# First raw-Bass version of the fused MoE layer and tanh recurrence: chunked three-stage pipeline over four engines with hand-placed semaphores

A Trainium2 kernel in raw Bass, reviewed for correctness before it was run.

## The reference

~~~python
import numpy as np
import jax
import jax.numpy as jnp
def _softmax(x, axis=-1):
    return jax.nn.softmax(x, axis=axis)
def _gelu(x):
    return jax.nn.gelu(x, approximate=True)
def _silu(x):
    return jax.nn.silu(x)
def _sigmoid(x):
    return jax.nn.sigmoid(x)
def _layernorm(x, axis=-1, eps=1e-05):
    m = jnp.mean(x, axis=axis, keepdims=True)
    v = jnp.var(x, axis=axis, keepdims=True)
    return (x - m) / jnp.sqrt(v + eps)
def _scatter_add(tgt, idx, src, axis=0):
    return tgt.at[idx].add(src)
def _segment_sum(src, seg, n):
    return jax.ops.segment_sum(src, seg, n)
kernel_name = 'mk_cond_resid_d2_seqx_r4_d364fd'
def setup_inputs(seed: int=0):
    np.random.seed(seed)
    _w = jnp.asarray
    def _rec_inputs():
        import jax
        import jax.numpy as jnp
        _rk = jax.random.key(seed)
        x = -0.0002928 + 1 * jax.random.normal(jax.random.fold_in(_rk, 1), (32, 256, 256), jnp.float32)
        _lenS = 256 - jax.random.randint(jax.random.fold_in(_rk, 7), (32,), 0, max(1, 256 // 4) + 1, jnp.int32)
        _lenS2 = 256 - jax.random.randint(jax.random.fold_in(_rk, 8), (32,), 0, max(1, 256 // 4) + 1, jnp.int32)
        cond_1024 = 0.000887014 + 1.03683 * jax.random.normal(jax.random.fold_in(_rk, 11), (32, 256), jnp.float32)
        return (x, cond_1024)
    x, cond_1024 = _rec_inputs()
    def _L0_cond_setup():
        import jax, jax.numpy as jnp
        import numpy as np
        TOP_K = 2
        N_EXPERTS = 8
        N_SHARED = 1
        EPS = 1e-09
        key = jax.random.key(seed)
        ks = jax.random.split(key, 10)
        B, T, d = (2, 512, 256)
        h_s, h_r, E = (512, 128, N_EXPERTS)
        return {'x': jax.random.normal(ks[0], (B, T, d), jnp.float32), 't_emb': jax.random.normal(ks[1], (B, d), jnp.float32), 'router_w': jax.random.normal(ks[2], (E, d), jnp.float32) * 0.01, 'router_t_w': jax.random.normal(ks[3], (E, d), jnp.float32) * 0.01, 'router_bias': jnp.zeros((E,), jnp.float32), 'sw1': jax.random.normal(ks[4], (h_s, d), jnp.float32) * 0.02, 'sw3': jax.random.normal(ks[5], (h_s, d), jnp.float32) * 0.02, 'sw2': jax.random.normal(ks[6], (d, h_s), jnp.float32) * 0.02, 'rw1': jax.random.normal(ks[7], (E, h_r, d), jnp.float32) * 0.02, 'rw2': jax.random.normal(ks[8], (E, d, h_r), jnp.float32) * 0.02}
    _L0_cond_all = _L0_cond_setup()
    _L0_cond_in = {k: v for k, v in _L0_cond_all.items() if k in ('router_w', 'router_t_w', 'router_bias', 'sw1', 'sw3', 'sw2', 'rw1', 'rw2')}
    del _L0_cond_all
    def _L1_cond_setup():
        import jax, jax.numpy as jnp
        import numpy as np
        N, T, D, H = (64, 128, 256, 256)
        key = jax.random.key(seed)
        k1, k2, k3, k4 = jax.random.split(key, 4)
        x = jax.random.normal(k1, (N, T, D), dtype=jnp.float32)
        h0 = jax.random.normal(k2, (N, H), dtype=jnp.float32)
        Wx = jax.random.normal(k3, (D, H), dtype=jnp.float32) / np.sqrt(D)
        Wh = jax.random.normal(k4, (H, H), dtype=jnp.float32) / np.sqrt(H)
        b = jnp.zeros((H,), dtype=jnp.float32)
        return {'x': x, 'h0': h0, 'Wx': Wx, 'Wh': Wh, 'b': b}
    _L1_cond_all = _L1_cond_setup()
    _L1_cond_in = {k: v for k, v in _L1_cond_all.items() if k in ('Wx', 'Wh', 'b')}
    del _L1_cond_all
    return {'x': x, 'cond_1024': cond_1024, 'L0_cond_router_w': _L0_cond_in['router_w'], 'L0_cond_router_t_w': _L0_cond_in['router_t_w'], 'L0_cond_router_bias': _L0_cond_in['router_bias'], 'L0_cond_sw1': _L0_cond_in['sw1'], 'L0_cond_sw3': _L0_cond_in['sw3'], 'L0_cond_sw2': _L0_cond_in['sw2'], 'L0_cond_rw1': _L0_cond_in['rw1'], 'L0_cond_rw2': _L0_cond_in['rw2'], 'L1_cond_Wx': _L1_cond_in['Wx'], 'L1_cond_Wh': _L1_cond_in['Wh'], 'L1_cond_b': _L1_cond_in['b']}
def reference(x, cond_1024, L0_cond_router_w, L0_cond_router_t_w, L0_cond_router_bias, L0_cond_sw1, L0_cond_sw3, L0_cond_sw2, L0_cond_rw1, L0_cond_rw2, L1_cond_Wx, L1_cond_Wh, L1_cond_b):
    import jax
    import jax.numpy as jnp
    def _L0_cond_ref(x, t_emb, router_w, router_t_w, router_bias, sw1, sw3, sw2, rw1, rw2):
        import jax, jax.numpy as jnp
        import numpy as np
        TOP_K = 2
        N_EXPERTS = 8
        N_SHARED = 1
        EPS = 1e-09
        B, T, C = x.shape
        N = B * T
        x_flat = x.reshape(N, C)
        shared_out = jnp.einsum('nh,dh->nd', jax.nn.silu(x_flat @ sw1.T) * (x_flat @ sw3.T), sw2)
        t_bias = t_emb @ router_t_w.T
        t_bias_flat = jnp.broadcast_to(t_bias[:, None, :], (B, T, N_EXPERTS)).reshape(N, N_EXPERTS)
        s = jax.nn.sigmoid((x_flat @ router_w.T + t_bias_flat).astype(jnp.float32))
        sel_scores = s + router_bias
        _, topk_idx = jax.lax.top_k(sel_scores, TOP_K)
        s_sel = jnp.take_along_axis(s, topk_idx, axis=1)
        denom = jnp.sum(s_sel, axis=1, keepdims=True)
        gates = jnp.where(denom > EPS, s_sel / (denom + EPS), 1.0 / TOP_K).astype(x.dtype)
        combine = jnp.sum(gates[:, :, None] * jax.nn.one_hot(topk_idx, N_EXPERTS, dtype=x.dtype), axis=1)
        H = jax.nn.gelu(jnp.einsum('nd,ehd->enh', x_flat, rw1), approximate=False)
        O = jnp.einsum('enh,edh->end', H, rw2)
        routed_out = jnp.einsum('end,ne->nd', O, combine)
        out = (shared_out + routed_out) / (N_SHARED + TOP_K)
        return out.reshape(B, T, C)
    def _L1_cond_ref(x, h0, Wx, Wh, b):
        import jax, jax.numpy as jnp
        import numpy as np
        N, T, D, H = (64, 128, 256, 256)
        xW = jnp.einsum('ntd,dh->nth', x, Wx) + b
        xW_t = jnp.swapaxes(xW, 0, 1)
        def step(prev_h, xw):
            next_h = jnp.tanh(prev_h @ Wh + xw)
            return (next_h, next_h)
        _, h_t = jax.lax.scan(step, h0, xW_t)
        return jnp.swapaxes(h_t, 0, 1)
    x = x + _L0_cond_ref(x, cond_1024, L0_cond_router_w, L0_cond_router_t_w, L0_cond_router_bias, L0_cond_sw1, L0_cond_sw3, L0_cond_sw2, L0_cond_rw1, L0_cond_rw2)
    x = x + _L1_cond_ref(x, cond_1024, L1_cond_Wx, L1_cond_Wh, L1_cond_b)
    return x
_drawn_inputs = setup_inputs
def setup_inputs(seed=0):
    import zlib
    import numpy as np
    out = dict(_drawn_inputs(seed))
    spreads = {'L0_cond_router_bias': (0.0, 0.757), 'L1_cond_b': (0.0, 0.687)}
    factors = {'L0_cond_router_w': 8.0,
     'L0_cond_router_t_w': 8.0,
     'L0_cond_sw1': 6.719,
     'L0_cond_sw3': 6.653,
     'L0_cond_sw2': 6.626,
     'L0_cond_rw1': 5.898,
     'L0_cond_rw2': 5.776}
    for name, (base, spread) in spreads.items():
        noise = np.random.default_rng([zlib.crc32(name.encode()), seed]).standard_normal(out[name].shape)
        drawn = base * np.exp(spread * noise) if base else spread * noise
        out[name] = jnp.asarray(drawn.astype(out[name].dtype))
    for name, factor in factors.items():
        out[name] = (out[name] * factor).astype(out[name].dtype)
    return out
~~~

## The kernel

A first version; none has passed the check yet.

The kernel cuts time into 16 chunks of 512 tokens. It software-pipelines the expert layer of chunk c, the end of that layer plus the start of the recurrence for chunk c-1, and the end of the recurrence for chunk c-2. Large matmuls use a hi/lo float32r split in three passes, while the router and the recurrent matmuls stay in fp32. Each recurrent step accumulates onto the input projection already in PSUM, and semaphores are counted per half of the state so that PE and ScalarE overlap tightly.

~~~python
from contextlib import ExitStack
import concourse.bass as bass
from concourse import mybir
F32 = mybir.dt.float32
F32R = mybir.dt.float32r
ALU = mybir.AluOpType
ACT = mybir.ActivationFunctionType
AX = mybir.AxisListType
P = 128
BATCH, TIME, DIM = 32, 256, 256
EXPERTS = 8
HIDDEN_SHARED = 512
STEPS = 16
TOK = STEPS * BATCH
CHUNKS = TIME // STEPS
KT = DIM // P
SHARED = HIDDEN_SHARED // P
BLOCKS = SHARED + EXPERTS
TILES = 2 * SHARED + EXPERTS
HALF = STEPS // 2
TT = TOK // P
LAG = 4
EPS = 1e-9
RING = [0, 1, 2] * 5 + [1]
W1, W3, W2, R1, R2, WX = 0, 1024, 2048, 3072, 5120, 7168
W_COLS = 7680
GROUPS = [(W1, W3), (W3, W2), (W2, R1), (R1, R2), (R2, WX), (WX, W_COLS)]
WH, COND, RW, RT, BH, RB, RANK = 0, 512, 768, 784, 800, 802, 810
S_COLS = 818
DOWN = {0: [(10, (0, 1), 1)], 1: [(11, (0, 1), 1)],
        4: [(0, (0,), 0)], 5: [(0, (1,), 0)], 6: [(1, (0,), 0)], 7: [(1, (1,), 0)],
        8: [(2, (0, 1), 0)], 9: [(3, (0, 1), 0)],
        **{10 + e: [(4 + e, (0, 1), 0)] for e in range(6)}}
ROUTER_OPS = 24
def moe_rnn(nc, x_in, w_in, s_in, scratch, out):
    with ExitStack() as ctx:
        def sb(name, shape, dt=F32):
            return ctx.enter_context(nc.sbuf_tensor(name, shape, dt))
        def pb(name, shape):
            return ctx.enter_context(nc.psum_tensor(name, shape, F32))
        def sem(name):
            return ctx.enter_context(nc.semaphore(name))
        w_raw = sb("w_raw", [P, W_COLS])
        w_hi = sb("w_hi", [P, W_COLS], F32R)
        w_lo = sb("w_lo", [P, W_COLS], F32R)
        small = sb("small", [P, S_COLS])
        x = [sb(f"x{p}", [P, KT, TOK]) for p in range(2)]
        x_hi = [sb(f"x_hi{p}", [P, KT, TOK], F32R) for p in range(2)]
        x_lo = [sb(f"x_lo{p}", [P, KT, TOK], F32R) for p in range(2)]
        x1 = [sb(f"x1_{p}", [P, KT, TOK]) for p in range(2)]
        x1_hi = sb("x1_hi", [P, KT, TOK], F32R)
        x1_lo = sb("x1_lo", [P, KT, TOK], F32R)
        h = [sb(f"h{p}", [P, KT, TOK]) for p in range(2)]
        gate_bc = [sb(f"gate_bc{p}", [P, 4, TT, EXPERTS, 32]) for p in range(2)]
        g = [sb(f"g{i}", [P, TOK]) for i in range(2)]
        u = sb("u", [P, TOK])
        hs = [sb(f"hs{i}", [P, TOK]) for i in range(2)]
        hs_hi = [sb(f"hs_hi{i}", [P, TOK], F32R) for i in range(3)]
        hs_lo = [sb(f"hs_lo{i}", [P, TOK], F32R) for i in range(3)]
        t_bias = sb("t_bias", [P, EXPERTS])
        logit = sb("logit", [P, TT, EXPERTS])
        score = sb("score", [P, TT, EXPERTS])
        sel = sb("sel", [P, TT, EXPERTS])
        hit = sb("hit", [P, TT, EXPERTS])
        first = sb("first", [P, TT, EXPERTS])
        second = sb("second", [P, TT, EXPERTS])
        top = sb("top", [P, TT])
        den = sb("den", [P, TT])
        inv = sb("inv", [P, TT])
        big = sb("big", [P, TT])
        comb = sb("comb", [P, TT, EXPERTS])
        comb_t = [sb(f"comb_t{p}", [P, 32]) for p in range(2)]
        up = [pb(f"up{i}", [P, TOK]) for i in range(3)]
        acc = [pb(f"acc{m}", [P, TOK]) for m in range(KT)]
        rec = [pb(f"rec{i}", [P, KT, HALF * BATCH]) for i in range(2)]
        route = pb("route", [P, 512])
        small_loaded = sem("small_loaded")
        w_loaded = [sem(f"w_loaded{i}") for i in range(len(GROUPS))]
        x_loaded = [sem(f"x_loaded{p}") for p in range(2)]
        comb_stored = sem("comb_stored")
        gate_loaded = [sem(f"gate_loaded{p}") for p in range(2)]
        out_stored = [sem(f"out_stored{p}") for p in range(2)]
        w_hi_done = sem("w_hi_done")
        w_lo_done = sem("w_lo_done")
        x_hi_done = sem("x_hi_done")
        x_lo_done = sem("x_lo_done")
        t_bias_done = sem("t_bias_done")
        t_bias_copied = sem("t_bias_copied")
        route_done = sem("route_done")
        logit_done = sem("logit_done")
        score_done = sem("score_done")
        router_step = sem("router_step")
        up_done = sem("up_done")
        down_done = sem("down_done")
        act_done = sem("act_done")
        u_done = sem("u_done")
        hs_done = sem("hs_done")
        hi_done = sem("hi_done")
        lo_done = sem("lo_done")
        x1_done = sem("x1_done")
        x1_hi_done = sem("x1_hi_done")
        x1_lo_done = sem("x1_lo_done")
        wx_done = sem("wx_done")
        rec_done = sem("rec_done")
        h_done = sem("h_done")
        out_done = sem("out_done")
        block = ctx.enter_context(nc.Block())
        def schedule(eng, prologue, body):
            prologue()
            body(0, 0, new=True, one=False, two=False, nxt=True)
            body(1, 1, new=True, one=True, two=False, nxt=True)
            with eng.Fori(1, CHUNKS // 2 - 1) as pair:
                for par in range(2):
                    body(pair * 2 + par, par, new=True, one=True, two=True, nxt=True)
            body(CHUNKS - 2, 0, new=True, one=True, two=True, nxt=True)
            body(CHUNKS - 1, 1, new=True, one=True, two=True, nxt=False)
            body(CHUNKS, 0, new=False, one=True, two=True, nxt=False)
            body(CHUNKS + 1, 1, new=False, one=False, two=True, nxt=False)
        def known(c, n):
            return isinstance(c, int) and c == n
        def below(c, n):
            return isinstance(c, int) and c < n
        def nth(c, par):
            return c * 8 + (16 - 8 * par)
        @block.sync
        def _(sp):
            def load_x(c, par):
                sp.dma_start(x[par][:, :, :], x_in[bass.ts(c, P), :].rearrange("p (k n) -> p k n", k=KT)
                             ).then_inc(x_loaded[par], 16)
            def load_w(n):
                a, b = GROUPS[n]
                sp.dma_start(w_raw[:, a:b], w_in[:, a:b]).then_inc(w_loaded[n], 16)
            def gates(c, par):
                sp.wait_ge(router_step, c * ROUTER_OPS + ROUTER_OPS)
                if not below(c, 2):
                    sp.wait_ge(gate_loaded[par], nth(c - 2, par))
                rows = scratch[par * P:(par + 1) * P, :]
                sp.dma_start(rows, comb_t[par][:, :]).then_inc(comb_stored, 16)
                sp.wait_ge(comb_stored, c * 16 + 16)
                if not below(c, 2):
                    sp.wait_ge(hs_done, c * BLOCKS - BLOCKS)
                flat = rows.rearrange("(o p) j -> o (p j)", o=1)
                sp.dma_start(gate_bc[par][:, :, :, :, :].rearrange("p q t e j -> p (q t e j)"),
                             flat.broadcast_to([P, P * 32])).then_inc(gate_loaded[par], 16)
            def prologue():
                load_x(0, 0)
                load_w(0)
                load_w(1)
                load_x(1, 1)
                for n in range(2, len(GROUPS)):
                    load_w(n)
            def body(c, par, new, one, two, nxt):
                if known(c, 0):
                    gates(0, 0)
                if nxt and not known(c, 0):
                    sp.wait_ge(x1_done, c * KT)
                    load_x(c + 1, 1 - par)
                if two:
                    sp.wait_ge(out_done, c - 1)
                    sp.dma_start(out[bass.ts(c - 2, P), :].rearrange("p (k n) -> p k n", k=KT),
                                 x1[par][:, :, :]).then_inc(out_stored[par], 16)
                if nxt:
                    gates(c + 1, 1 - par)
            schedule(sp, prologue, body)
            for par in range(2):
                sp.wait_ge(out_stored[par], 16 * (CHUNKS // 2))
        @block.tensor
        def _(pe):
            def three(dst, col, hi, lo, start, stop, inc=None):
                wh, wl = w_hi[:, col:col + P], w_lo[:, col:col + P]
                pe.matmul(dst, wh, hi, start=start, stop=False, skip_group_check=True)
                pe.matmul(dst, wh, lo, start=False, stop=False, skip_group_check=True)
                mm = pe.matmul(dst, wl, hi, start=False, stop=stop, skip_group_check=True)
                if inc is not None:
                    mm.then_inc(inc, 1)
            def router(c, par):
                if not known(c, 0):
                    pe.wait_ge(logit_done, c)
                for t in range(TT):
                    for k in range(KT):
                        mm = pe.matmul(route[:, t * EXPERTS:(t + 1) * EXPERTS],
                                       x[par][:, k, t * P:(t + 1) * P],
                                       small[:, RW + k * EXPERTS:RW + (k + 1) * EXPERTS],
                                       start=(k == 0), stop=(k == KT - 1))
                mm.then_inc(route_done, 1)
            def recur(q, r, par):
                col = (r % HALF) * BATCH
                for k in range(KT):
                    if r:
                        prev = h[par][:, k, (r - 1) * BATCH:r * BATCH]
                    elif known(q, 0):
                        prev = small[:, COND + k * P:COND + k * P + BATCH]
                    else:
                        prev = h[1 - par][:, k, TOK - BATCH:TOK]
                    if r or not known(q, 0):
                        pe.wait_ge(h_done, q * (KT * STEPS) + (KT * (r - 1) + k + 1))
                    for m in range(KT):
                        mm = pe.matmul(rec[r // HALF][:, m, col:col + BATCH],
                                       small[:, WH + k * DIM + m * P:WH + k * DIM + (m + 1) * P],
                                       prev, start=False, stop=(k == KT - 1), skip_group_check=True)
                        if k == KT - 1:
                            mm.then_inc(rec_done, 1)
            def input_part(q, half):
                n0 = half * HALF * BATCH
                for k in range(KT):
                    if half == 0:
                        pe.wait_ge(x1_lo_done, q * KT + (k + 1))
                    for m in range(KT):
                        last = k == KT - 1 and m == KT - 1
                        three(rec[half][:, m, :], WX + k * DIM + m * P,
                              x1_hi[:, k, n0:n0 + HALF * BATCH], x1_lo[:, k, n0:n0 + HALF * BATCH],
                              k == 0 and m == 0, False, wx_done if last else None)
            def up_tile(c, i, par):
                back, prev = 0, i - 1
                while RING[prev % TILES] != RING[i]:
                    prev -= 1
                if prev < 0:
                    back, prev = 1, prev + TILES
                if not (known(c, 0) and back):
                    if prev >= 2 * SHARED:
                        pe.wait_ge(act_done, c * BLOCKS + (prev - SHARED + 1 - back * BLOCKS))
                    elif prev % 2:
                        pe.wait_ge(hs_done, c * BLOCKS + (prev // 2 + 1 - back * BLOCKS))
                    else:
                        pe.wait_ge(u_done, c * SHARED + (prev // 2 + 1 - back * SHARED))
                if i == 0:
                    pe.wait_ge(x_lo_done, c + 1)
                if known(c, 0):
                    if i in (0, 1, 2 * SHARED):
                        pe.wait_ge(w_lo_done, {0: 1, 1: 2, 2 * SHARED: 4}[i])
                for k in range(KT):
                    if i < 2 * SHARED:
                        col = (W3 if i % 2 else W1) + k * HIDDEN_SHARED + (i // 2) * P
                    else:
                        col = R1 + k * EXPERTS * P + (i - 2 * SHARED) * P
                    three(up[RING[i]][:, :], col, x_hi[par][:, k, :], x_lo[par][:, k, :],
                          k == 0, k == KT - 1, up_done if k == KT - 1 else None)
            def down(c, b, ms):
                if ms[0] == 0:
                    pe.wait_ge(lo_done, c * BLOCKS + (b + 1))
                    if b == 0 and not known(c, 0):
                        pe.wait_ge(x1_done, c * KT)
                    if known(c, 0) and b in (0, SHARED):
                        pe.wait_ge(w_lo_done, 3 if b == 0 else 5)
                for m in ms:
                    col = (W2 + b * DIM if b < SHARED else R2 + (b - SHARED) * DIM) + m * P
                    three(acc[m][:, :], col, hs_hi[b % 3][:, :], hs_lo[b % 3][:, :],
                          b == 0, b == BLOCKS - 1, down_done if m == KT - 1 else None)
            def prologue():
                pe.wait_ge(small_loaded, 16)
                for k in range(KT):
                    mm = pe.matmul(route[:, 64:64 + EXPERTS], small[:, COND + k * P:COND + (k + 1) * P],
                                   small[:, RT + k * EXPERTS:RT + (k + 1) * EXPERTS],
                                   start=(k == 0), stop=(k == KT - 1))
                mm.then_inc(t_bias_done, 1)
                pe.wait_ge(t_bias_copied, 1)
                pe.wait_ge(x_loaded[0], 16)
                router(0, 0)
            def body(c, par, new, one, two, nxt):
                for i in range(STEPS):
                    if i < LAG and two:
                        recur(c - 2, STEPS - LAG + i, par)
                    if i >= LAG and one:
                        recur(c - 1, i - LAG, 1 - par)
                    if new:
                        up_tile(c, i, par)
                    for b, ms, back in DOWN.get(i, []):
                        if back and one:
                            down(c - 1, b, ms)
                        if not back and new:
                            down(c, b, ms)
                    if i == LAG - 1 and one:
                        if known(c, 1):
                            pe.wait_ge(w_lo_done, 6)
                        input_part(c - 1, 0)
                    if i == LAG + 2 and one:
                        input_part(c - 1, 1)
                    if i == LAG + 1 and nxt:
                        pe.wait_ge(x_loaded[1 - par], nth(c + 1, 1 - par))
                        router(c + 1, 1 - par)
            schedule(pe, prologue, body)
        @block.scalar
        def _(act):
            def split_w(n):
                a, b = GROUPS[n]
                act.wait_ge(w_loaded[n], 16)
                act.copy(w_hi[:, a:b], w_raw[:, a:b]).then_inc(w_hi_done, 1)
            def split_x(c, par):
                act.wait_ge(x_loaded[par], nth(c, par))
                if not below(c, 2):
                    act.wait_ge(up_done, c * TILES - TILES)
                act.copy(x_hi[par][:, :, :], x[par][:, :, :]).then_inc(x_hi_done, 1)
            def squash(c, b):
                tile = 2 * b if b < SHARED else b + SHARED
                act.wait_ge(up_done, c * TILES + (tile + 1))
                if not (known(c, 0) and b < 2):
                    act.wait_ge(hs_done, c * BLOCKS + (b - 1))
                if b < SHARED:
                    ins = act.activation(g[b % 2][:, :], up[RING[tile]][:, :], ACT.Tanh, scale=0.5)
                else:
                    ins = act.activation(g[b % 2][:, :], up[RING[tile]][:, :], ACT.Gelu)
                ins.then_inc(act_done, 1)
            def high(c, b):
                act.wait_ge(hs_done, c * BLOCKS + (b + 1))
                if not (known(c, 0) and b < 3):
                    act.wait_ge(down_done, c * BLOCKS + (b - 2))
                act.copy(hs_hi[b % 3][:, :], hs[b % 2][:, :]).then_inc(hi_done, 1)
            def recur(q, r, par):
                if r == 0 and not below(q, 2):
                    act.wait_ge(out_done, q - 1)
                col = (r % HALF) * BATCH
                for m in range(KT):
                    act.wait_ge(rec_done, q * (KT * STEPS) + (KT * r + m + 1))
                    act.activation(h[par][:, m, r * BATCH:(r + 1) * BATCH],
                                   rec[r // HALF][:, m, col:col + BATCH], ACT.Tanh,
                                   bias=small[:, BH + m:BH + m + 1]).then_inc(h_done, 1)
            def sigmoid(c):
                act.wait_ge(logit_done, c + 1)
                if not known(c, 0):
                    act.wait_ge(router_step, c * ROUTER_OPS)
                act.activation(score[:, :, :], logit[:, :, :], ACT.Sigmoid).then_inc(score_done, 1)
            def prologue():
                act.dma_start(small[:, :], s_in[:, :]).then_inc(small_loaded, 16)
                split_x(0, 0)
                split_w(0)
                split_w(1)
                act.wait_ge(small_loaded, 16)
            def body(c, par, new, one, two, nxt):
                for i in range(STEPS):
                    if i == 0 and one:
                        squash(c - 1, BLOCKS - 1)
                    if new and i in (1, 3, 5, 7):
                        squash(c, i // 2)
                    if new and i > 8:
                        squash(c, SHARED + i - 9)
                    if i < LAG and two:
                        recur(c - 2, STEPS - LAG + i, par)
                    if i >= LAG and one:
                        recur(c - 1, i - LAG, 1 - par)
                    if i == 0 and one:
                        high(c - 1, BLOCKS - 1)
                    if i == 2 and one:
                        for k in range(KT):
                            act.wait_ge(x1_done, c * KT - KT + (k + 1))
                            if not known(c, 1):
                                act.wait_ge(wx_done, c * 2 - 2)
                            act.copy(x1_hi[:, k, :], x1[1 - par][:, k, :]).then_inc(x1_hi_done, 1)
                    if new and i in (2, 4, 6, 8):
                        high(c, i // 2 - 1)
                    if new and i > 8:
                        high(c, SHARED + i - 9)
                    if i == 5 and nxt:
                        split_x(c + 1, 1 - par)
                    if known(c, 0):
                        if i in (1, 4, 6, 8):
                            split_w({1: 2, 4: 3, 6: 4, 8: 5}[i])
                        if i == 2:
                            sigmoid(0)
                    if i == 6 and nxt:
                        sigmoid(c + 1)
            schedule(act, prologue, body)
        @block.vector
        def _(dve):
            def low_w(n):
                a, b = GROUPS[n]
                dve.wait_ge(w_hi_done, n + 1)
                dve.tensor_tensor(w_lo[:, a:b], w_raw[:, a:b], w_hi[:, a:b].bitcast(F32), ALU.subtract
                                  ).then_inc(w_lo_done, 1)
            def low_x(c, par):
                dve.wait_ge(x_hi_done, c + 1)
                dve.tensor_tensor(x_lo[par][:, :, :], x[par][:, :, :], x_hi[par][:, :, :].bitcast(F32),
                                  ALU.subtract).then_inc(x_lo_done, 1)
            def half_silu(c, j):
                dve.wait_ge(act_done, c * BLOCKS + (j + 1))
                dve.scalar_tensor_tensor(out=u[:, :], in0=g[j % 2][:, :], scalar=1.0,
                                         in1=up[RING[2 * j]][:, :], op0=ALU.add, op1=ALU.mult
                                         ).then_inc(u_done, 1)
            def shared_product(c, j):
                dve.wait_ge(u_done, c * SHARED + (j + 1))
                dve.wait_ge(up_done, c * TILES + (2 * j + 2))
                dve.scalar_tensor_tensor(out=hs[j % 2][:, :], in0=u[:, :], scalar=0.5,
                                         in1=up[RING[2 * j + 1]][:, :], op0=ALU.mult, op1=ALU.mult
                                         ).then_inc(hs_done, 1)
            def routed_product(c, e, par):
                b = SHARED + e
                if e == 0:
                    dve.wait_ge(gate_loaded[par], nth(c, par))
                dve.wait_ge(act_done, c * BLOCKS + (b + 1))
                dve.tensor_tensor(hs[b % 2][:, :].rearrange("p (t q j) -> p t q j", t=TT, q=4),
                                  g[b % 2][:, :].rearrange("p (t q j) -> p t q j", t=TT, q=4),
                                  gate_bc[par][:, :, :, e, :].rearrange("p q t j -> p t q j"),
                                  ALU.mult).then_inc(hs_done, 1)
            def low(c, b):
                dve.wait_ge(hi_done, c * BLOCKS + (b + 1))
                dve.tensor_tensor(hs_lo[b % 3][:, :], hs[b % 2][:, :], hs_hi[b % 3][:, :].bitcast(F32),
                                  ALU.subtract).then_inc(lo_done, 1)
            def each(a):
                return a.rearrange("p (t o) -> p t o", o=1).broadcast_to([P, TT, EXPERTS])
            def per_expert(a):
                return a.rearrange("p (o e) -> p o e", o=1).broadcast_to([P, TT, EXPERTS])
            def logits(c):
                dve.wait_ge(route_done, c + 1)
                if known(c, 0):
                    dve.wait_ge(t_bias_copied, 1)
                else:
                    dve.wait_ge(score_done, c)
                dve.tensor_tensor(logit[:, :, :],
                                  route[:, 0:TT * EXPERTS].rearrange("p (t e) -> p t e", t=TT),
                                  per_expert(t_bias[:, :]), ALU.add).then_inc(logit_done, 1)
            def routing_pick(c):
                base = c * ROUTER_OPS
                dve.wait_ge(score_done, c + 1)
                dve.tensor_tensor(sel[:, :, :], score[:, :, :], per_expert(small[:, RB:RB + EXPERTS]),
                                  ALU.add).then_inc(router_step, 1)
                for n, one in ((1, first), (7, second)):
                    dve.wait_ge(router_step, base + n)
                    dve.tensor_reduce(top[:, :], sel[:, :, :], AX.X, ALU.max).then_inc(router_step, 1)
                    dve.wait_ge(router_step, base + (n + 1))
                    dve.tensor_tensor(hit[:, :, :], sel[:, :, :], each(top[:, :]), ALU.is_equal
                                      ).then_inc(router_step, 1)
                    dve.wait_ge(router_step, base + (n + 2))
                    dve.tensor_tensor(hit[:, :, :], hit[:, :, :],
                                      per_expert(small[:, RANK:RANK + EXPERTS]), ALU.mult
                                      ).then_inc(router_step, 1)
                    dve.wait_ge(router_step, base + (n + 3))
                    dve.tensor_reduce(top[:, :], hit[:, :, :], AX.X, ALU.max).then_inc(router_step, 1)
                    dve.wait_ge(router_step, base + (n + 4))
                    dve.tensor_tensor(one[:, :, :], hit[:, :, :], each(top[:, :]), ALU.is_equal
                                      ).then_inc(router_step, 1)
                    if one is first:
                        dve.wait_ge(router_step, base + (n + 5))
                        dve.scalar_tensor_tensor(out=sel[:, :, :], in0=first[:, :, :], scalar=-3.0e38,
                                                 in1=sel[:, :, :], op0=ALU.mult, op1=ALU.add
                                                 ).then_inc(router_step, 1)
            def routing_weights(c, par):
                base = c * ROUTER_OPS
                dve.wait_ge(router_step, base + 12)
                dve.tensor_tensor(second[:, :, :], first[:, :, :], second[:, :, :], ALU.add
                                  ).then_inc(router_step, 1)
                dve.wait_ge(router_step, base + 13)
                dve.tensor_tensor(comb[:, :, :], second[:, :, :], score[:, :, :], ALU.mult
                                  ).then_inc(router_step, 1)
                dve.wait_ge(router_step, base + 14)
                dve.tensor_reduce(den[:, :], comb[:, :, :], AX.X, ALU.add).then_inc(router_step, 1)
                dve.wait_ge(router_step, base + 15)
                dve.tensor_scalar(inv[:, :], den[:, :], EPS, None, ALU.add).then_inc(router_step, 1)
                dve.tensor_scalar(big[:, :], den[:, :], EPS, None, ALU.is_gt).then_inc(router_step, 1)
                dve.wait_ge(router_step, base + 16)
                dve.reciprocal(inv[:, :], inv[:, :]).then_inc(router_step, 1)
                dve.wait_ge(router_step, base + 18)
                dve.tensor_tensor(inv[:, :], inv[:, :], big[:, :], ALU.mult).then_inc(router_step, 1)
                dve.tensor_scalar(big[:, :], big[:, :], -0.5, 0.5, ALU.mult, ALU.add
                                  ).then_inc(router_step, 1)
                dve.wait_ge(router_step, base + 19)
                dve.tensor_tensor(comb[:, :, :], comb[:, :, :], each(inv[:, :]), ALU.mult
                                  ).then_inc(router_step, 1)
                dve.wait_ge(router_step, base + 20)
                dve.tensor_tensor(second[:, :, :], second[:, :, :], each(big[:, :]), ALU.mult
                                  ).then_inc(router_step, 1)
                dve.wait_ge(router_step, base + 22)
                dve.tensor_tensor(comb[:, :, :], comb[:, :, :], second[:, :, :], ALU.add
                                  ).then_inc(router_step, 1)
                dve.wait_ge(router_step, base + 23)
                if not below(c, 2):
                    dve.wait_ge(comb_stored, c * 16 - 16)
                dve.transpose(comb_t[par][:, :], comb[:, :, :].rearrange("p t e -> p (t e)")
                              ).then_inc(router_step, 1)
            def residual(c, par, m):
                if m == 0:
                    dve.wait_ge(down_done, c * BLOCKS + BLOCKS)
                    if not below(c, 2):
                        dve.wait_ge(out_stored[par], nth(c - 2, par))
                dve.scalar_tensor_tensor(out=x1[par][:, m, :], in0=acc[m][:, :], scalar=1.0 / 3.0,
                                         in1=x[par][:, m, :], op0=ALU.mult, op1=ALU.add
                                         ).then_inc(x1_done, 1)
            def low_x1(c, par, k):
                dve.wait_ge(x1_hi_done, c * KT + (k + 1))
                dve.tensor_tensor(x1_lo[:, k, :], x1[par][:, k, :], x1_hi[:, k, :].bitcast(F32),
                                  ALU.subtract).then_inc(x1_lo_done, 1)
            def output(c, par):
                dve.wait_ge(h_done, c * (KT * STEPS) + KT * STEPS)
                dve.tensor_tensor(x1[par][:, :, :], x1[par][:, :, :], h[par][:, :, :], ALU.add
                                  ).then_inc(out_done, 1)
            def prologue():
                dve.wait_ge(t_bias_done, 1)
                dve.tensor_copy(t_bias[:, :], route[:, 64:64 + EXPERTS]).then_inc(t_bias_copied, 1)
                low_x(0, 0)
                low_w(0)
                low_w(1)
                logits(0)
            def body(c, par, new, one, two, nxt):
                for i in range(STEPS):
                    if i == 0 and one:
                        routed_product(c - 1, EXPERTS - 1, 1 - par)
                        low(c - 1, BLOCKS - 1)
                    if i in (1, 3, 5, 7) and new:
                        half_silu(c, i // 2)
                    if i == 2 and one:
                        residual(c - 1, 1 - par, 0)
                        residual(c - 1, 1 - par, 1)
                    if i in (2, 4, 6, 8) and new:
                        shared_product(c, i // 2 - 1)
                    if i == 2 and one:
                        low_x1(c - 1, 1 - par, 0)
                        low_x1(c - 1, 1 - par, 1)
                    if i == 5 and nxt:
                        logits(c + 1)
                    if i == 6 and nxt:
                        low_x(c + 1, 1 - par)
                    if i == 3 and known(c, 0):
                        routing_pick(0)
                        routing_weights(0, 0)
                    if i == 7 and nxt:
                        routing_pick(c + 1)
                    if i == 8 and nxt:
                        routing_weights(c + 1, 1 - par)
                    if i in (2, 4, 6, 8) and new:
                        low(c, i // 2 - 1)
                    if i > 8 and new:
                        routed_product(c, i - 9, par)
                        low(c, SHARED + i - 9)
                    if i == 4 and two:
                        output(c - 2, par)
                    if known(c, 0) and i in (1, 4, 6, 8):
                        low_w({1: 2, 4: 3, 6: 4, 8: 5}[i])
            schedule(dve, prologue, body)
def kernel(x, cond_1024, L0_cond_router_w, L0_cond_router_t_w, L0_cond_router_bias, L0_cond_sw1,
           L0_cond_sw3, L0_cond_sw2, L0_cond_rw1, L0_cond_rw2, L1_cond_Wx, L1_cond_Wh, L1_cond_b):
    import numpy as np
    import concourse.bacc as bacc
    from concourse.bass_utils import run_bass_kernel_spmd
    def rows(a):
        a = np.asarray(a).reshape(KT, P, -1)
        return a.transpose(1, 0, 2).reshape(P, -1)
    def cols(a):
        return rows(np.asarray(a).T)
    x_np = np.asarray(x).reshape(BATCH, CHUNKS, STEPS, KT, P).transpose(1, 4, 3, 2, 0)
    x_np = np.ascontiguousarray(x_np).reshape(CHUNKS * P, KT * TOK)
    sw2, rw1, rw2 = np.asarray(L0_cond_sw2), np.asarray(L0_cond_rw1), np.asarray(L0_cond_rw2)
    w_np = np.concatenate([
        cols(L0_cond_sw1), cols(L0_cond_sw3),
        sw2.T.reshape(SHARED, P, DIM).transpose(1, 0, 2).reshape(P, -1),
        cols(rw1.reshape(EXPERTS * P, DIM)),
        rw2.transpose(2, 0, 1).reshape(P, -1),
        rows(L1_cond_Wx)], axis=1)
    cond = cols(np.tile(np.asarray(cond_1024), (P // BATCH, 1)))
    bias = np.broadcast_to(np.asarray(L0_cond_router_bias)[None, :], (P, EXPERTS))
    rank = np.broadcast_to(np.arange(EXPERTS, 0, -1, dtype=np.float32)[None, :], (P, EXPERTS))
    s_np = np.concatenate([rows(L1_cond_Wh), cond, cols(L0_cond_router_w), cols(L0_cond_router_t_w),
                           rows(L1_cond_b), bias, rank], axis=1)
    nc = bacc.Bacc("TRN2", target_bir_lowering=False, num_devices=1)
    arrays = {"x_in": x_np, "w_in": np.ascontiguousarray(w_np), "s_in": np.ascontiguousarray(s_np)}
    ins = [nc.dram_tensor(n, a.shape, F32, kind="ExternalInput").ap() for n, a in arrays.items()]
    scratch = nc.dram_tensor("scratch", (2 * P, 32), F32, kind="Internal").ap()
    out = nc.dram_tensor("out", (CHUNKS * P, KT * TOK), F32, kind="ExternalOutput").ap()
    moe_rnn(nc, *ins, scratch, out)
    got = run_bass_kernel_spmd(nc, [arrays], core_ids=[0]).results[0]["out"]
    got = got.reshape(CHUNKS, P, KT, STEPS, BATCH).transpose(4, 0, 3, 2, 1)
    return np.ascontiguousarray(got).reshape(BATCH, TIME, DIM)
~~~

## The check

The check is the build for the chip, then a run in the instruction-level simulator with its race detector on. The run must end, and the outputs must be finite and agree with the reference within bounds. The ways it can end:

A. it passes
B. a data race: two accesses to the same memory (SBUF, PSUM or DRAM) that nothing orders, a PSUM bank conflict among them
C. a semaphore race: a wait that different increments can meet, or an increment or clear that is not ordered with a wait and can change what the wait sees
D. deadlock or hang: instructions wait on each other for ever, whether the build finds the cycle, the simulator stops, or the run times out
E. NaN or inf turns up in an output or on the way
F. wrong values: finite, but they differ from the reference by more than the check allows
G. a read of memory that was never written or still holds another tile's data, or an access out of bounds
H. the build refuses the kernel: no space, an operand or instruction that the hardware rules do not allow, or a check of the builder such as low-precision accumulation
I. the chip stops the program with an error

## The review, before the run

**Space.** SBUF comes to about 201 KB per partition: three weight copies 92 KB, `gate_bc` 32 KB, the x/x1/h family about 49 KB, the rest small. That is under the roughly 208 KiB usable. PSUM is 3 `up` + 2 `acc` + 2 `rec` + 1 `route`, exactly 8 banks.

**`up` ring.** `RING` gives tiles 0, 1, 2 of a new chunk the predecessors 12, 15, 14. Tile 0 waits `act_done >= 12c-3`, which is squash 8 of the previous chunk. Tiles whose predecessor is an even shared tile wait `u_done`, those whose predecessor is an odd one `hs_done`. ACT and DVE never read one `up` bank unordered. Safe.

**`acc`.** `down(c, 0)` waits `x1_done >= 2c`, so both residual reads are finished. Safe.

**`route`.** PE waits `logit_done`, and DVE waits `route_done`. Each column group closes before the next `start`. Safe.

**`g`, `hs`, `hs_hi`, `hs_lo`.** The reuse distances 2 and 3 divide 12. The waits `hs_done >= 12c+b-1` and `down_done >= 12c+b-2` name the right predecessors. Safe.

**Router steps.** The increments number exactly 24. Every DVE read of a just-written tile has a wait. The in-place rewrite of `big` after its read in step 19 is write-after-read on one in-order engine, a small risk.

**DMA buffers.** `nth` yields 16, 32, … for each parity. `x`, `x1`, `gate_bc`, `comb_t` and `scratch` are each guarded before reuse. In the loop's first trip, `nth(-1, 1)` is 0 and passes harmlessly. The final `out_stored` wait of 128 equals 8 stores of 16.

**Deadlock.** Walking bodies 0, 1, 2, 16 and 17, each wait between PE, ACT and DVE is met by the same or an earlier slot. For example, `down(c-1, 11)` at i=1 needs `low` from DVE slot 0, which needs `high` from ACT slot 0. No cycle found.

**Values and layout.** Host packing, the 32×32 transpose order (q, t, e, j), the silu form, the rank tie-break and the 1/3 factor all agree with the reference. In `input_part` only the first matmul of a bank has `start`, so m=1 finds cleared bits and overwrites. The recurrent matmuls then accumulate. No unwritten memory is read.

**`rec`: the least trusted place.** `rec[i]` is `[P, KT, HALF * BATCH]`, exactly one 2 KiB bank, so both m halves and eight steps share it. PE increments `rec_done` after k=1, m=0 and at once issues k=1, m=1 into the same bank. ACT wakes on `rec_done >= 32q + 2r + 1` and reads `rec[r // HALF][:, 0, col:col + BATCH]`. Nothing orders that read with the m=1 write. At q=0, r=0 (body 1, i=4), count 1 releases ACT while the fourth matmul is still to be written.

The other direction is open too. `pe.wait_ge(h_done, q * (KT * STEPS) + (KT * (r - 1) + k + 1))` with k=0 waits only for the m=0 tanh of step r-1. PE then writes step r's columns of the bank while ACT may still read m=1 of step r-1. Only r=0 and r=8 change bank. In bodies 16 and 17 there are no up tiles to separate the steps, so this overlap is likely in time as well.

The addresses are disjoint, but the Trainium skill's PSUM page says a PE write and a ScalarE read in one bank and quadrant collide even at disjoint columns. It asks for semaphores by bank. Both accesses cover all four quadrants. Elsewhere the kernel keeps one consumer per bank, and only here does it order by column. A checker that treats PSUM by bank should report this pair first.

**Build.** The float32r operands are all written as F32R by ACT or DVE. `tensor_tensor` uses at most three free dimensions, and at most one operand is in PSUM. Register-valued waits in `Fori` leave some doubt.

Chances: A 21%, B 57%, C 4%, D 4%, E 1%, F 3%, G 1%, H 8%, I 1%.

Forecast: B

## The result

The version failed with a data race.

~~~text
PsumBankConflict: PSUM bank conflict (core 0): Activation READ(rec0) and the earlier PE WRITE(rec0) both use PSUM bank 5, partitions 0-31, and nothing orders them: the earlier instruction is PE instruction #226 and engine Activation is only synchronized with PE instructions through #225. Two engines may not access one 2048-byte PSUM bank within the same 32-partition quadrant at the same time, reads included and whether or not their bytes overlap (here partitions 0-127 on PE and 0-127 on Activation): the bank is one single-ported RAM per partition and the hardware does not arbitrate. On trn2 the NEFF runs to completion and NRT reports TRAINIUM_NC_ERROR_TYPE_PSUM_COLLISION (NRT_EXEC_COMPLETED_WITH_ERR, code 1004), a colliding read can return corrupted data and a colliding Activation or DVE write is mostly dropped; measured for every pairing of a PE write, an Activation read or write and a DVE read or write in one block, clean across quadrants and across banks. Order the two with a semaphore wait, or put them on different banks. (neuron-cc's scheduler fences such pairs, in a pass concourse does not run; Tile serializes the accesses to each PSUM bank.)
Prior Instruction I-462 :  PE Matmult out=[dt.float32@rec0_set+256:[[512, 128], [1, 32]]] in=[dt.float32@small_set+640:[[818, 128], [1, 32]], dt.float32@small_set+384:[[818, 128], [1, 128]]] start_tensor_calc=False stop_tensor_calc=True tile_size=(128, 128) tile_position=(0, 0)  update:S[rec_done]++1
Current Instruction I-2533 : ACT Activation wait:S[rec_done]>=1 out=[dt.float32@h0_set:[[1024, 128], [1, 32]]] in=[dt.float32@rec0_set:[[512, 128], [1, 32]], dt.float32@small_set+800:[[818, 128], [1, 1]], 1, 0] func=ActivationFunctionType.Tanh  update:S[h_done]++1
~~~

## The repair

A later version passed the same check. Against the failing version:

~~~diff
--- before.py
+++ after.py
@@ -17,7 +17,6 @@
 SHARED = HIDDEN_SHARED // P
 BLOCKS = SHARED + EXPERTS
 TILES = 2 * SHARED + EXPERTS
-HALF = STEPS // 2
 TT = TOK // P
 LAG = 4
 EPS = 1e-9
@@ -72,7 +71,7 @@
         comb_t = [sb(f"comb_t{p}", [P, 32]) for p in range(2)]
         up = [pb(f"up{i}", [P, TOK]) for i in range(3)]
         acc = [pb(f"acc{m}", [P, TOK]) for m in range(KT)]
-        rec = [pb(f"rec{i}", [P, KT, HALF * BATCH]) for i in range(2)]
+        rec = [pb(f"rec{m}", [P, TOK]) for m in range(KT)]
         route = pb("route", [P, 512])
         small_loaded = sem("small_loaded")
         w_loaded = [sem(f"w_loaded{i}") for i in range(len(GROUPS))]
@@ -184,32 +183,29 @@
                                        start=(k == 0), stop=(k == KT - 1))
                 mm.then_inc(route_done, 1)
             def recur(q, r, par):
-                col = (r % HALF) * BATCH
-                for k in range(KT):
-                    if r:
-                        prev = h[par][:, k, (r - 1) * BATCH:r * BATCH]
-                    elif known(q, 0):
-                        prev = small[:, COND + k * P:COND + k * P + BATCH]
-                    else:
-                        prev = h[1 - par][:, k, TOK - BATCH:TOK]
-                    if r or not known(q, 0):
-                        pe.wait_ge(h_done, q * (KT * STEPS) + (KT * (r - 1) + k + 1))
-                    for m in range(KT):
-                        mm = pe.matmul(rec[r // HALF][:, m, col:col + BATCH],
+                for m in range(KT):
+                    for k in range(KT):
+                        if r:
+                            prev = h[par][:, k, (r - 1) * BATCH:r * BATCH]
+                        elif known(q, 0):
+                            prev = small[:, COND + k * P:COND + k * P + BATCH]
+                        else:
+                            prev = h[1 - par][:, k, TOK - BATCH:TOK]
+                        if m == 0 and (r or not known(q, 0)):
+                            pe.wait_ge(h_done, q * (KT * STEPS) + (KT * (r - 1) + k + 1))
+                        mm = pe.matmul(rec[m][:, r * BATCH:(r + 1) * BATCH],
                                        small[:, WH + k * DIM + m * P:WH + k * DIM + (m + 1) * P],
                                        prev, start=False, stop=(k == KT - 1), skip_group_check=True)
-                        if k == KT - 1:
-                            mm.then_inc(rec_done, 1)
-            def input_part(q, half):
-                n0 = half * HALF * BATCH
+                    mm.then_inc(rec_done, 1)
+            def input_part(q):
+                if not known(q, 0):
+                    pe.wait_ge(h_done, q * (KT * STEPS))
                 for k in range(KT):
-                    if half == 0:
-                        pe.wait_ge(x1_lo_done, q * KT + (k + 1))
+                    pe.wait_ge(x1_lo_done, q * KT + (k + 1))
                     for m in range(KT):
                         last = k == KT - 1 and m == KT - 1
-                        three(rec[half][:, m, :], WX + k * DIM + m * P,
-                              x1_hi[:, k, n0:n0 + HALF * BATCH], x1_lo[:, k, n0:n0 + HALF * BATCH],
-                              k == 0 and m == 0, False, wx_done if last else None)
+                        three(rec[m][:, :], WX + k * DIM + m * P, x1_hi[:, k, :], x1_lo[:, k, :],
+                              k == 0, False, wx_done if last else None)
             def up_tile(c, i, par):
                 back, prev = 0, i - 1
                 while RING[prev % TILES] != RING[i]:
@@ -272,9 +268,7 @@
                     if i == LAG - 1 and one:
                         if known(c, 1):
                             pe.wait_ge(w_lo_done, 6)
-                        input_part(c - 1, 0)
-                    if i == LAG + 2 and one:
-                        input_part(c - 1, 1)
+                        input_part(c - 1)
                     if i == LAG + 1 and nxt:
                         pe.wait_ge(x_loaded[1 - par], nth(c + 1, 1 - par))
                         router(c + 1, 1 - par)
@@ -308,11 +302,10 @@
             def recur(q, r, par):
                 if r == 0 and not below(q, 2):
                     act.wait_ge(out_done, q - 1)
-                col = (r % HALF) * BATCH
                 for m in range(KT):
                     act.wait_ge(rec_done, q * (KT * STEPS) + (KT * r + m + 1))
                     act.activation(h[par][:, m, r * BATCH:(r + 1) * BATCH],
-                                   rec[r // HALF][:, m, col:col + BATCH], ACT.Tanh,
+                                   rec[m][:, r * BATCH:(r + 1) * BATCH], ACT.Tanh,
                                    bias=small[:, BH + m:BH + m + 1]).then_inc(h_done, 1)
             def sigmoid(c):
                 act.wait_ge(logit_done, c + 1)
@@ -343,7 +336,7 @@
                         for k in range(KT):
                             act.wait_ge(x1_done, c * KT - KT + (k + 1))
                             if not known(c, 1):
-                                act.wait_ge(wx_done, c * 2 - 2)
+                                act.wait_ge(wx_done, c - 1)
                             act.copy(x1_hi[:, k, :], x1[1 - par][:, k, :]).then_inc(x1_hi_done, 1)
                     if new and i in (2, 4, 6, 8):
                         high(c, i // 2 - 1)
~~~

## Which parts matter

Each of these was run through the same check:

- only the part of the repair at lines 75 to 75 (from `rec = [pb(f"rec{i}", [P, KT, HALF * BATCH]) for i in range(2)]`) of the failing version: was refused by the build ("IndexError: too many indices for AP: access pattern is 2-dimensional, but 3 were indexed /   line 281, in _: schedule(pe, prologue, body) /   line 111, in schedule: body(1, 1, new=True, one=True, two=False, nxt=True)")
- only the part of the repair at lines 315 to 346 (from `rec[r // HALF][:, m, col:col + BATCH], ACT.Tanh,`) of the failing version: was refused by the build ("IndexError: slice (Some(0), Some(32), None) for dimension 1 is out of range [0, 2] for [128, 2, 256] /   line 361, in _: schedule(act, prologue, body) /   line 111, in schedule: body(1, 1, new=True, one=True, two=False, nxt=True)")
- the repair without its part at lines 20 to 20 (from `HALF = STEPS // 2`) of the failing version: passed the check

## Why

**The fault.** The line `rec = [pb(f"rec{i}", [P, KT, HALF * BATCH]) for i in range(2)]` gives each `rec` tensor 2 × 256 fp32 per partition, which is exactly one 2048-byte bank. Both halves `m` of eight recurrent steps share that bank. The semaphores, however, hand over one `m` at a time.

PE runs k outside and m inside, and increments `rec_done` after each k=1 matmul. ACT waits `act.wait_ge(rec_done, q * (KT * STEPS) + (KT * r + m + 1))` before each tanh.

**The message, decoded.** The PE write reads its weights at `small_set+384`, which is WH + 1·256 + 1·128, so k=1, m=1. Its moving operand at `small_set+640` is COND + 128, which among the recurrent matmuls only q=0, r=0 uses. Its output `rec0_set+256` is the m=1 half, column 0.

The ACT read starts at `rec0_set`, takes its bias from `small_set+800` (BH, so m=0), and waits for `rec_done` to reach 1. The matmul k=1, m=0 supplies that 1. The next PE instruction, k=1, m=1, writes the same bank, and its own increment would be the second. ACT is therefore ordered through #225 but not #226. The columns are disjoint; the bank and all partitions are the same.

**The other direction.** By reading, a second gap exists. For step r+1, k=0, PE waits only for the m=0 tanh of step r. Unless the new step changes bank (steps 0 and 8), it then writes the bank from which ACT may still be reading m=1. The run stopped at the first conflict, so this one is not confirmed by a tool.

**The repair.** It changes the layout to one bank per m: `rec = [pb(f"rec{m}", [P, TOK]) for m in range(KT)]`.
- While PE writes step r into `rec[1]`, ACT reads `rec[0]`.
- The loop now has m outside. The first write of step r+1 goes to `rec[0]` after the m=0 tanh. The k=1 wait for the m=1 tanh precedes any write to `rec[1]`. With k still outside, the k=0, m=1 matmul would write `rec[1]` too early (by reading, not run).

This is a cure, because every PE and ACT pair on a `rec` bank is now ordered.

**What follows from the layout.**
- Each bank now holds all 16 steps of a chunk, so `input_part(q)` overwrites banks that step 15 of the previous chunk used. `pe.wait_ge(h_done, q * (KT * STEPS))` orders that. The preceding `recur` has waited only through step 14.
- `start` becomes `k == 0`, because each m now has a bank of its own to clear.
- The two calls of `input_part` become one, so `wx_done` rises once per chunk and ACT's wait becomes `c - 1`. By counting, the old `c * 2 - 2` could never be met at c=2 (not run).

**What has no part in it.** Removing `HALF` is tidying: the repair without that part passed. The allocation alone and the ACT lines alone were refused by the build for indexing reasons. Those runs show that layout and users must change together. They do not isolate the loop order, the `h_done` wait or the `start` flag, and the PE lines alone were not run.

**Not settled.** Keeping the layout and handing over both m together might also satisfy the checker. ACT would wait for count 2r+2 (plus 32q) before its first read, and PE would wait for both tanhs before its first write. That was not run.

## On a chip

Yes, whenever the two accesses meet in time. The Trainium skill's page "PSUM — Partial Sum Buffer" reports that a TensorE write and a ScalarE read on one bank and quadrant raise `PSUM_COLLISION` even at disjoint columns: the run completes with status 1004 and the read can return wrong data. How often they would meet in this kernel was not measured.

## The review in hindsight

The review was right, and named the very pair the tool reported: "At q=0, r=0 (body 1, i=4), count 1 releases ACT while the fourth matmul is still to be written."

The deciding step was to compute the size of `rec[i]` as exactly one bank, and then to ask what orders accesses by bank and not by column. Checking columns alone would have found every read correctly preceded by its own matmul.

It also found the opposite gap, through the `h_done` wait at k=0. The tool did not reach that one, but the new layout and the loop reordering in the repair together close it.

The doubt left on the in-place rewrite of `big` and on register-valued waits in `Fori` did not show in this check: the repaired version leaves both as they were and passed. One sentence was too broad: "Elsewhere the kernel keeps one consumer per bank" does not hold for the even shared `up` tiles, which ACT's tanh and DVE's `half_silu` both read; `act_done` orders the two.

## What to carry to other kernels

Compute each PSUM tensor's bytes per partition and list which banks every engine touches; order accesses by bank and 32-partition quadrant, not by column. When a semaphore is split to release half of a result early, check that the other half lies in another bank, in both directions: the consumer's read against the producer's next write, and the producer's restart against the consumer's last read. When the bank layout changes, recheck together the loop order, the `start` flag per bank, the wait before the bank is reused, and each semaphore count that depends on the number of calls.
